# A change to a kernel

A Trainium2 kernel in Tile for eight cores. Each change is traced through the code before it is run; then its result is given, and at the end why.

## The inputs

From the reference program:

~~~python
kernel_name = 'mk_macaron_d1_jaxref_r8_39ad1c'
~~~

The reference program's inputs, by name, type and shape, before any split over the cores:

~~~text
L0_attn_x: bfloat16 [2, 1024, 128]
L0_attn_Wq: bfloat16 [128, 128]
L0_attn_Wk: bfloat16 [128, 128]
L0_attn_Wv: bfloat16 [128, 128]
L0_attn_Wb: bfloat16 [128, 4]
L0_attn_qc_w: bfloat16 [128, 4]
L0_attn_kc_w: bfloat16 [128, 4]
L0_attn_vc_w: bfloat16 [128, 4]
L0_attn_fir_s: bfloat16 [4, 32, 3]
L0_attn_fir_l: bfloat16 [4, 32, 31]
L0_attn_gW1: bfloat16 [640, 64]
L0_attn_gb1: bfloat16 [64]
L0_attn_gW2: bfloat16 [64, 4]
L0_attn_gb2: bfloat16 [4]
L0_attn_temp: bfloat16 [4]
L0_attn_eps_floor: bfloat16 [4, 4]
L0_attn_onorm_w: bfloat16 [32]
L0_attn_Wo: bfloat16 [128, 128]
L0_ffn_gate_w: bfloat16 [128, 8]
L0_ffn_gate_b: bfloat16 [8]
L0_ffn_w1: bfloat16 [8, 128, 512]
L0_ffn_b1: bfloat16 [8, 512]
L0_ffn_w2: bfloat16 [8, 512, 128]
L0_ffn_b2: bfloat16 [8, 128]
~~~

## The kernel

This version passes the check below. Parts that the changes do not touch are left out, as marked.

~~~python
import contextlib
import ml_dtypes
import numpy as np
import concourse.bass as bass
from concourse import mybir
from concourse.kernels.custom_comms.mesh import tile_mesh_allgather_device
A = mybir.ActivationFunctionType
O = mybir.AluOpType
X = mybir.AxisListType.X
f32 = mybir.dt.float32
bf = mybir.dt.bfloat16
GROUPS = [list(range(8))]
HALO = 33
NT = 256 + HALO
ND = 1
NM = 8 - ND
PDT = f32
def input_shard_spec():
    return {}
def _consts():
    i = np.arange(128)
    ident = np.eye(128)
# ... lines 23 to 27 left out
    amask = 1.0 * ((i[:, None] // 32 == i[None, :] // 32) & (i[:, None] <= i[None, :]))
# ... lines 29 to 52 left out
    cf = np.concatenate([ident, np.tile(np.arange(8)[None] / 16.0, (128, 1))], 1)
    core = np.zeros((8, 128, 8))
# ... lines 55 to 60 left out
def kernel(tc, ins, outs):
# ... lines 62 to 64 left out
    V, S, G, PE, SP = nc.vector, nc.scalar, nc.gpsimd, nc.tensor, nc.sync
# ... lines 66 to 72 left out
    with st:
# ... lines 74 to 76 left out
        def T(shape, dt, name):
            return sb.tile(shape, dt, name=name)
        def PS(name, dt=f32, tag="b", bufs=None):
            bufs = bufs or (3 if tag in "bh" else 2)
            return ps.tile([128, 512 if dt == f32 else 1024], dt, name=name, tag=tag, bufs=bufs)
        def after(i):
            return tc.issue_after(i.ins)
        NCB = cb_np.shape[1]
        NCF = cf_np.shape[1]
# ... lines 86 to 99 left out
        def ldw1(eng, e0, e1):
            eng.dma_start(out=w1[:, e0:e1, :], in_=W1[e0:e1].rearrange("e d h -> d e h"))
        def ldw2(eng, e0, e1):
            eng.dma_start(out=w2[:, e0:e1].rearrange("p e c d -> p e (c d)"), in_=W2[e0:e1].rearrange("e (p c) d -> p e (c d)", c=4))
# ... lines 104 to 130 left out
        core = T([128, 8], f32, "core")
        SP.dma_start(out=core[:], in_=cored[bass.ds(pid, 1), :, :].rearrange("o p k -> p (o k)"))
        off = [0]
        def cut(n, rows=128):
            ap = cb[:rows, off[0] : off[0] + n]
            off[0] += n
            return ap
        ident = cut(128)
        mmask = cut(128)
        amask = cut(128)
        p0 = cut(32)
        headm = cut(4)
# ... lines 143 to 147 left out
        rep64 = cr[:, 128:256]
        identf = cf[:, 0:128]
        iota8 = cf[:, 128:136]
        rowb = T([1, 128], bf, "rowb")
# ... lines 152 to 169 left out
        SP.dma_start(out=gw1x[:], in_=gW1[0:128, :])
        SP.dma_start(out=wb[:], in_=ins["L0_attn_Wb"][:, :])
        wo = T([128, 128], bf, "wo")
        SP.dma_start(out=wo[:], in_=ins["L0_attn_Wo"][:, :])
        eps5 = T([128, 1], f32, "eps5")
        V.memset(eps5[:], 1e-5)
        eps6 = T([128, 1], f32, "eps6")
        V.memset(eps6[:], 1e-6)
        mhalf = T([128, 4], f32, "mhalf")
        V.memset(mhalf[:], -0.5)
        one1 = T([1, 128], bf, "one1")
        V.memset(one1[:], 1.0)
        G.memset(ones, 1.0)
        warm = T([128, 512], bf, "warm")
        V.memset(warm[:], 0.0)
        hot = T([128, 512], bf, "hot")
        V.memset(hot[:], 0.5)
        S.preload_act_table(A.Sqrt)
        def dum(n, N=512):
            pwm = PS("pwm")
            for _ in range(n):
                i = PE.matmul(pwm[:, 0:N], lhsT=hot[:, 0:128], rhs=hot[:, 0:N], start=True, stop=True)
            return i
        dum(7)
        ev = T([128, 11, 64], bf, "ev")
        V.memset(ev[:, bass.ds(vpid, 3), :], 0.0)
        V.memset(ev[:, 0:3, :], 0.0)
        gw = T([128, 8], f32, "gw")
        pgc = PS("pgc", tag="h")
        PE.matmul(pgc[:, 0:8], lhsT=ones, rhs=gwb[:], start=True, stop=True)
        gb = T([128, 8], f32, "gb")
        identb = T([128, 128], bf, "identb")
        V.tensor_copy(identb[:], identf)
        b1 = T([128, 4, 8], f32, "b1")
        lnp = []
        def layernorm(nm, tiles, nt, gap=None):
            bs = T([128, nt, 6], f32, nm + "bs")
            mv = T([128, nt, 2], f32, nm + "mv")
            for t, (ap, P) in enumerate(tiles):
                V.bn_stats(bs[:P, t, :], ap)
                V.bn_aggr(mv[:P, t, :], bs[:P, t, :])
            rs = T([128, nt], f32, nm + "rs")
            sd = T([128, nt], f32, nm + "sd")
            lnp.append(S.activation(sd[:], mv[:, :, 1], A.Sqrt, bias=eps5[:]))
            if gap:
                gap()
            V.reciprocal(rs[:], sd[:])
            return mv, rs
        hbuf = {"f1": [T([128, 4, 384], bf, "f1h%d" % e) for e in range(ND + 1)], "f2": [T([128, 4, 256], bf, "f2h%d" % e) for e in range(ND + 1)]}
        for e in range(ND + 1):
            V.memset(hbuf["f1"][e][:, :, NT:384], 0.0)
        swt = {nm: [T([128, n], bf, nm + "swt%d" % k) for k in range(2)] for nm, n in (("f1", 384), ("f2", 256))}
        for nm in ("f1", "f2"):
            for k in range(2):
                G.memset(swt[nm][k][:], 0.0)
        def ffn(nm, xt, nt, acc, fin=None, mid=None):
            C_ = [0, 128, 256][:nt]
            N = 256 + (HALO if nt == 3 else 0)
            M = 128 * nt
            f1 = nt == 3
            B8 = [128, nt, 8]
            ptr = PS(nm + "ptr", bf if f1 else f32, tag="g")
            xf = T([128, M], f32, nm + "xf")
            for t in range(nt):
                PE.transpose(ptr[:, C_[t] : C_[t] + 128], xt[:, t, :], identb[:] if f1 else identf)
            S.activation(xf[:], ptr[:, :M], A.Copy)
            if f1:
                pt = PS("pt_b1", bf, tag="h")
                for c in range(4):
                    PE.transpose(pt[:, 8 * c : 8 * c + 8], b1c[:8, c, :], identb[:8, :8])
                pgb = PS("pgb", tag="h")
                PE.matmul(pgb[:, 0:8], lhsT=one1[:], rhs=gbb[:], start=True, stop=True)
                def gap():
                    V.scalar_tensor_tensor(gw[:], pgc[:, 0:8], -1.0 / 128, gwb[:], op0=O.mult, op1=O.add)
                    V.tensor_copy(gb[:], pgb[:, 0:8])
                    V.tensor_copy(b1[:].rearrange("p a b -> p (a b)"), pt[:, 0:32])
            mv, rs = layernorm(nm, [(xt[:, t, :], 128) for t in range(nt)], nt, gap if f1 else None)
            with after(lnp[-1]):
                S.preload_act_table(A.Gelu)
            pl = PS(nm + "pl", tag="g")
            for t in range(nt):
                PE.matmul(pl[:, 8 * t : 8 * t + 8], lhsT=xf[:, C_[t] : C_[t] + 128], rhs=gw[:], start=True, stop=True)
            dum(3 if f1 else 1)
            xq = T([128, nt, 128], bf, nm + "xq")
            ptq = PS(nm + "ptq", bf)
            xb = T([128, N], bf, nm + "xb")
            for t in range(nt):
                V.tensor_scalar(xq[:, t, :], xt[:, t, :], mv[:, t, 0:1], rs[:, t : t + 1], op0=O.subtract, op1=O.mult)
                P = min(128, N - C_[t])
                PE.transpose(ptq[:, C_[t] : C_[t] + P], xq[:P, t, :], identb[:P, :P])
            dum(2 if f1 else 1)
            if f1:
                mid[0]()
            lg = T(B8, f32, nm + "lg")
            for t in range(nt):
                V.scalar_tensor_tensor(lg[:, t, :], pl[:, 8 * t : 8 * t + 8], rs[:, t : t + 1], gb[:], op0=O.mult, op1=O.add)
            V.tensor_copy(xb[:], ptq[:, :N])
            m = T([128, nt], f32, nm + "m")
            V.tensor_reduce(m[:], lg[:], axis=X, op=O.max)
            cd = T(B8, f32, nm + "cd")
            for t in range(nt):
                V.scalar_tensor_tensor(cd[:, t, :], lg[:, t, :], m[:, t : t + 1], iota8, op0=O.is_lt, op1=O.max)
            ix = T([128, nt], f32, nm + "ix")
            V.tensor_reduce(ix[:], cd[:], axis=X, op=O.min)
            sel = T(B8, bf, nm + "sel")
            i = V.tensor_tensor(sel[:], iota8.unsqueeze(1).broadcast_to(B8), ix[:].unsqueeze(2).broadcast_to(B8), op=O.is_equal)
            dl = T(B8, f32, nm + "dl")
            V.tensor_tensor(dl[:], lg[:], m[:].unsqueeze(2).broadcast_to(B8), op=O.subtract)
            th = T(B8, f32, nm + "th")
            h_ = hbuf[nm]
            for c in range(4):
                p1 = PS(nm + "p1")
                PE.matmul(p1[:, :N], lhsT=w1c[:, 0, c, :], rhs=xb[:], start=True, stop=True)
                S.activation(h_[0][:, c, :N], p1[:, :N], A.Gelu, bias=b1[:, c, 0:1])
                if c == 1:
                    S.activation(th[:], dl[:], A.Tanh, scale=0.5)
            if f1:
                folds1()
            psl = PS(nm + "psl", bf, tag="g")
            for t in range(nt):
                PE.transpose(psl[:8, C_[t] : C_[t] + 128], sel[:, t, :], identb[:])
            selT = swt[nm][0]
            V.tensor_copy(selT[:8, :], psl[:8, :M])
            if f1:
                mid[1]()
            xm = T([128, NM, N], bf, nm + "xm")
            p1m = []
            def mask(e):
                pm = PS(nm + "pmk", tag="g")
                PE.matmul(pm[:, :N], lhsT=ee[:, e, :], rhs=selT[:, :N], start=True, stop=True)
                V.tensor_tensor(xm[:, e, :], xb[:], pm[:, :N], op=O.mult)
            for e in range(2):
                mask(e)
            for c in range(4):
                p1m.append(PS(nm + "p1m", tag="b" if c < 3 else "h"))
                PE.matmul(p1m[c][:, :N], lhsT=b1c[:, c, :], rhs=selT[:, :N], start=True, stop=False)
            den = T(B8, f32, nm + "den")
            ex = T(B8, f32, nm + "ex")
            sx = T([128, nt], f32, nm + "sx")
            wg = T(B8, f32, nm + "wg")
            wgq = T(B8, bf, nm + "wgq")
            wgT = swt[nm][1]
            for e in range(NM):
                if e + 2 < NM:
                    mask(e + 2)
                if e + 3 == NM:
                    V.tensor_scalar(den[:], th[:], -0.5, 0.5, op0=O.mult, op1=O.add)
                    V.reciprocal(den[:], den[:])
                    V.scalar_tensor_tensor(ex[:], th[:], 1.0, den[:], op0=O.add, op1=O.mult)
                    V.tensor_reduce(sx[:], ex[:], axis=X, op=O.add)
                    V.reciprocal(sx[:], sx[:])
                    V.tensor_tensor(wg[:], sel[:], sx[:].unsqueeze(2).broadcast_to(B8), op=O.mult)
                    V.tensor_tensor(wgq[:], sel[:], sx[:].unsqueeze(2).broadcast_to(B8), op=O.mult)
                for c in range(4):
                    PE.matmul(p1m[c][:, :N], lhsT=w1c[:, ND + e, c, :], rhs=xm[:, e, :], start=False, stop=e == NM - 1)
# ... lines 325 to 330 left out
            V.tensor_copy(wgT[:8, :], pw[:8, :M])
            order = (2, 0, 1) if f1 else (0, 1)
            def accum(p2s, ts, e0, e1):
                for e in range(e0, e1):
                    for p2, t in zip(p2s, ts):
                        ap = p2[:, 128 * (e - e0) : 128 * (e - e0) + 128]
                        if t == 2 and e:
                            yh = sb.tile([128, 128], f32, name=nm + "yh", tag="yh", bufs=4)
                            S.activation(yh[:], ap, A.Copy, scale=wg[:, t, e : e + 1])
                            G.tensor_tensor(acc[:, t, :], acc[:, t, :], yh[:], op=O.add)
                        else:
                            dst = fin if fin is not None and e == 7 else acc
                            V.scalar_tensor_tensor(dst[:, t, :], ap, wg[:, t, e : e + 1], acc[:, t, :], op0=O.mult, op1=O.add)
            pb2 = PS(nm + "pb2", tag="g")
            p2 = PS(nm + "p2", tag="h")
# ... lines 346 to 348 left out
            for t in order:
                PE.matmul(pb2[:, 128 * t : 128 * t + 128], lhsT=wgT[:, C_[t] : C_[t] + 128], rhs=b2[:], start=True, stop=True)
            V.tensor_tensor(acc[:].rearrange("p a b -> p (a b)"), xt[:].rearrange("p a b -> p (a b)"), pb2[:, 0:M], op=O.add)
            accum([p2[:, 128 * t : 128 * t + 128] for t in range(nt)], range(nt), 0, 1)
            for k, (a, b) in enumerate(((1, 3), (3, 5), (5, 7), (7, 8))):
# ... lines 354 to 380 left out
        gw2bd = T([128, 2, 2, 4], bf, "gw2bd")
        b2t = T([128, 4, 4], f32, "b2t")
        wop = T([128, 128], bf, "wop")
        def folds0():
            G.tensor_tensor(dg[:], identb[:].unsqueeze(1).broadcast_to([128, 12, 128]), cw[:].rearrange("p a b -> p (a b)").unsqueeze(2).broadcast_to([128, 12, 128]), op=O.mult)
        def folds1():
            cwx = T([128, 3, 512], bf, "cwx")
            for k in range(3):
                pk = PS("pfold", tag="h")
                PE.matmul(pk[:], lhsT=ones, rhs=dg[:, 4 * k : 4 * k + 4, :].rearrange("p a b -> p (a b)"), start=True, stop=True)
                S.activation(cwx[:, k, :], pk[:], A.Copy)
                G.tensor_tensor(wf[:, :, k, :], cwx[:, k, :].rearrange("p (a b) -> p a b", a=4), wqkv[:, k, :].unsqueeze(1).broadcast_to([128, 4, 128]), op=O.mult)
        def foldfd(a, b):
            G.tensor_tensor(fd[:, a:b], identb[:].unsqueeze(1).broadcast_to([128, b - a, 128]), fw[:, a:b].unsqueeze(2).broadcast_to([128, b - a, 128]), op=O.mult)
        wse = T([32, 64], bf, "wse")
        wde = T([4, 2, 64], bf, "wde")
        def folds2r():
            G.tensor_copy(rowd[:, 0, :].rearrange("p (a b) -> p a b", a=2), rowb[:, 0:64].unsqueeze(1).broadcast_to([1, 2, 64]))
            G.tensor_copy(rowd[:, 1, :].rearrange("p (a b) -> p a b", a=4), rowb[:, 88:120].unsqueeze(1).broadcast_to([1, 4, 32]))
            G.tensor_copy(gw1d[:], gw1x[:].unsqueeze(1).broadcast_to([128, 2, 64]))
# ... lines 401 to 419 left out
        def folds2a():
            pst, pso = pss_
            S.activation(wse[:], pst[:32, 256:320], A.Copy)
            S.activation(wde[:].rearrange("p a b -> p (a b)"), pst[:4, 320:448], A.Copy)
            S.activation(wbm[:], pst[:, 0:256].rearrange("p (a b) -> p a b", a=4), A.Copy)
            S.activation(sm4[:, 0:30], pso[:, 0:30], A.Copy)
        def folds2b():
            V.tensor_scalar(rt[:], sm4[:, 4:8], 0.2, 10.0, op0=O.max, op1=O.min)
            V.reciprocal(rt[:], rt[:])
            G.tensor_tensor(wst[:], wse[:].unsqueeze(1).broadcast_to([32, 4, 64]), sm.unsqueeze(2).broadcast_to([32, 4, 64]), op=O.mult)
            for q in range(2):
                G.tensor_tensor(wsd[:, q], wde[:, q : q + 1, :].broadcast_to([4, 4, 64]), sm[:4, :].unsqueeze(2).broadcast_to([4, 4, 64]), op=O.mult)
            for r in range(4):
                G.tensor_tensor(wbd[:, r], wbm[:, r : r + 1, :].broadcast_to([128, 4, 64]), headm.unsqueeze(2).broadcast_to([128, 4, 64]), op=O.mult)
            G.tensor_scalar(flr[:], sm4[:, 8:24], 1e-7, 0.1, op0=O.max, op1=O.min)
            G.memset(gw2bd[:], 0.0)
            for k in range(2):
                q = slice(64 * k, 64 * k + 64)
                for hf in range(2):
                    G.tensor_scalar(gw2bd[q, hf, k, :], gw2b[q, :], rt[q, 2 * hf + k : 2 * hf + k + 1], None, op0=O.mult)
            G.tensor_tensor(b2t[:], sm4[:, 0:4].unsqueeze(1).broadcast_to([128, 4, 4]), rt[:].unsqueeze(2).broadcast_to([128, 4, 4]), op=O.mult)
            G.tensor_scalar(wop[:], wo[:], sm4[:, 25:26], None, op0=O.mult)
        x1 = T([128, 3, 128], f32, "x1")
        def mid0():
            folds0()
        def mid1():
            foldfd(0, 8)
            foldfd(8, 16)
            folds2r()
            foldfd(16, 25)
        with tc.manual_schedule(engines={mybir.EngineType.PE, mybir.EngineType.Pool, mybir.EngineType.DVE}):
            ffn("f1", xin, 3, x1, mid=(mid0, mid1, lambda: None))
            foldfd(25, 34)
            folds2()
            dum(5)
            mv, rs = layernorm("a", [(x1[:, t, :], 128) for t in (2, 0, 1)], 3)
            with after(lnp[-1]):
                folds2a()
                S.preload_act_table(A.Silu)
            xnb = T([128, 3, 128], bf, "xnb")
            pa = PS("pa", bf)
            pah = PS("pah", bf)
            xT = T([128, NT], bf, "xT")
            for t in range(2):
                V.tensor_scalar(xnb[:, t, :], x1[:, t, :], mv[:, t + 1, 0:1], rs[:, t + 1 : t + 2], op0=O.subtract, op1=O.mult)
                PE.transpose(pa[:, 128 * t : 128 * t + 128], xnb[:, t, :], ident)
            V.tensor_scalar(xnb[:HALO, 2, :], x1[:HALO, 2, :], mv[:HALO, 0, 0:1], rs[:HALO, 0:1], op0=O.subtract, op1=O.mult)
            PE.transpose(pah[:, 0:HALO], xnb[:HALO, 2, :], ident[:HALO, :HALO])
            dum(2)
            V.tensor_copy(xT[:, HALO:].rearrange("c (p n) -> c n p", n=2), pa[:, 0:256].rearrange("c (n p) -> c n p", n=2))
            V.tensor_scalar(xT[:, 0:HALO], pah[:, 0:HALO], core[:, 0:1], None, op0=O.mult)
            folds2b()
        def zero(p, n):
            PE.matmul(p[:, 0:n], lhsT=warm[:, 0:128], rhs=warm[:, 0:n], start=True, stop=False, skip_group_check=True)
        def hb(ap):
            return ap.unsqueeze(2).broadcast_to([128, 4, 32])
        def hv(ap):
            return ap.rearrange("p (h d) -> p h d", h=4)
        def hv2(ap):
            return ap.rearrange("p t (h d) -> p t h d", h=4)
        def hb2(ap):
            return ap.unsqueeze(3).broadcast_to([128, 2, 4, 32])
        H4 = [slice(32 * h, 32 * h + 32) for h in range(4)]
        DG = [(r, (r + k) % 4) for k in range(4) for r in range(4)]
        with tc.manual_schedule(engines={mybir.EngineType.PE, mybir.EngineType.DVE, mybir.EngineType.Activation, mybir.EngineType.Pool}):
            NV = NT - 3
            qk = T([128, 2, 2, 128], f32, "qk")
            sq = T([128, 2, 2, 128], f32, "sq")
# ... lines 488 to 509 left out
            for t in range(2):
                V.tensor_tensor(sq[:, t], qk[:, t], qk[:, t], op=O.mult)
                V.tensor_reduce(ss[:, t, :], sq[:, t].rearrange("p a (h b) -> p (a h) b", b=32), axis=X, op=O.add)
                if t == 0:
                    V.tensor_scalar(bt[:], bt[:], 0.5, 0.5, op0=O.mult, op1=O.add)
            pf = PS("pf", tag="g")
            taps = [0]
            def fir(n):
                for j in range(taps[0], min(34, taps[0] + n)):
                    if j < 3:
                        PE.matmul(pf[:, 0:256], lhsT=fd[:, j, :], rhs=vT[:, 28 + j : 284 + j], start=j == 0, stop=j == 2)
                    else:
                        PE.matmul(pf[:, 256:512], lhsT=fd[:, j, :], rhs=vT[:, j - 3 : j + 253], start=j == 3, stop=j == 33)
                taps[0] = min(34, taps[0] + n)
# ... lines 524 to 529 left out
            zero(pgt, 512)
            pg_ = [pgt[:, 256 * hf : 256 * hf + 256] for hf in range(2)]
            fir(20)
            for hf in range(2):
                PE.matmul(pg_[hf], lhsT=gw1d[:].rearrange("p a b -> p (a b)"), rhs=xT[:, HALO:], start=False, stop=False, skip_group_check=True)
                PE.matmul(pg_[hf], lhsT=wbd[:, 3, 2 * hf : 2 * hf + 2, :].rearrange("p a b -> p (a b)"), rhs=vT[:, 30:286], start=False, stop=False, skip_group_check=True)
            S.activation(ss[:], ss[:], A.Sqrt, bias=eps6[:])
            rn = T([128, 2, 8], f32, "rn")
# ... lines 538 to 546 left out
            G.tensor_tensor(hv2(vb[:]), hv2(vt[:]), hb2(bt[:]), op=O.mult)
            kkT = T([128, 2, 2, 128], bf, "kkT")
            qT = T([128, 2, 128], bf, "qT")
            for q, src in enumerate((kn, kb)):
                pk = PS("pkT", bf)
                for t in range(2):
                    PE.transpose(pk[:, 128 * t : 128 * t + 128], src[:, t, :], ident)
                if q:
                    S.activation(kkT[:, q].rearrange("p b c -> p (b c)"), pk[:, 0:256], A.Copy)
                else:
                    V.tensor_copy(kkT[:, q].rearrange("p b c -> p (b c)"), pk[:, 0:256])
            V.tensor_tensor(hv2(qn[:]), hv2(qk[:, :, 0, :]), hb2(rn[:, :, 0:4]), op=O.mult)
            pq = PS("pqT", bf)
            for t in range(2):
                PE.transpose(pq[:, 128 * t : 128 * t + 128], qn[:, t, :], ident)
            S.activation(qT[:].rearrange("p a b -> p (a b)"), pq[:, 0:256], A.Copy)
            def xpand(E, dst, src):
                E.tensor_tensor(dst, src.unsqueeze(2).broadcast_to([128, 4, 4, 32]), headm.unsqueeze(1).unsqueeze(3).broadcast_to([128, 4, 4, 32]), op=O.mult)
            stt = T([128, 2, 4, 2, 4], f32, "stt")
            G.memset(stt[:], 1.0)
            bsq = T([128, 2, 4, 128], f32, "bsq")
            br = T([128, 2, 4, 128], bf, "br")
            knx = T([128, 2, 4, 4, 32], bf, "knx")
            for t in range(2):
                xpand(G, knx[:, t], hv(kn[:, t, :]))
            G.tensor_copy(br[:, :, 3, :], vt[:])
            z0 = T([128, 2, 2, 4, 64], bf, "z0")
            zz = [[z0[:, t]] + [T([128, 2, 4, 64], bf, "z%d_%d" % (t, k)) for k in range(1, 5)] for t in range(2)]
            amx = T([128, 2, 4, 128], bf, "amx")
            H2 = [slice(64 * r, 64 * r + 64) for r in range(2)]
            for h in range(4):
                pg = PS("pgm")
                pgv = pg[:, 0:256].rearrange("p (t a d) -> p t a d", a=2, t=2)
                for t in range(2):
                    for a in range(2):
                        for r in range(2):
                            PE.matmul(pgv[H2[r], t, a, :], lhsT=kkT[H4[h], a, t, H2[r]], rhs=kkT[H4[h], 1 - a, t, H2[r]], start=True, stop=True, tile_position=(32 * h, 64 * r))
                V.tensor_tensor(z0[:, :, :, h, :], pgv, mmask.rearrange("p (a d) -> p a d", a=2).unsqueeze(1).broadcast_to([128, 2, 2, 64]), op=O.mult)
            py = [PS("py%d" % t, tag="h") for t in range(2)]
            pyv = [p[:, 0:256].rearrange("p (h a d) -> p h a d", h=4, a=2) for p in py]
            for t in range(2):
                zero(py[t], 256)
                PE.matmul(pyv[t][:, :, 0, :], lhsT=ident, rhs=vb[:, t, :], start=False, stop=False, skip_group_check=True)
                PE.matmul(pyv[t][:, :, 1, :], lhsT=ident, rhs=kb[:, t, :], start=False, stop=False, skip_group_check=True)
            def gat(h):
                pg = PS("pgat")
                pav = pg[:, 0:256].rearrange("p (t d) -> p t d", t=2)
                for t in range(2):
                    PE.matmul(pav[:, t, :], lhsT=kkT[H4[h], 0, t, :], rhs=qT[H4[h], t, :], start=True, stop=True, tile_position=(32 * h, 0))
                return V.tensor_tensor(amx[:, :, h, :], pav, amask.unsqueeze(1).broadcast_to([128, 2, 128]), op=O.mult)
            fir(4)
            yb = [[T([128, 4, 2, 32], bf, "y%d_%d" % (t, k)) for k in range(6)] for t in range(2)]
            for t in range(2):
                S.activation(yb[t][0][:], pyv[t], A.Copy)
            for k in range(5):
                if k < 4:
                    for t in range(2):
                        z = zz[t][k]
                        zn = zz[t][k + 1]
                        pm = PS("pm")
                        pmv = pm[:, 0:512].rearrange("p (a h d) -> p a h d", a=2, h=4)
                        for a in range(2 if k < 3 else 1):
                            for h in range(4):
                                for r in range(2):
                                    PE.matmul(pmv[H2[r], a, h, :], lhsT=z[H2[r], 1 - a, h, :], rhs=z[H2[r], a, h, :], start=True, stop=True, tile_position=(64 * r, 64 * r))
                        if k == 3:
                            V.tensor_copy(zn[:, 0], pmv[:, 0])
                        elif t == 0:
                            V.tensor_copy(zn[:], pmv)
                        else:
                            S.activation(zn[:], pmv, A.Copy)
                for t in range(2):
                    z = zz[t][k]
                    for h in range(4):
                        for r in range(2):
                            PE.matmul(pyv[t][H2[r], h, :, :], lhsT=z[H2[r], 0, h, :], rhs=yb[t][k][H2[r], h, :, :], start=False, stop=k == 4, tile_position=(64 * r, 64 * r), skip_group_check=True)
                    if t == 0 and k == 4:
                        V.tensor_copy(yb[t][k + 1][:], pyv[t])
                    else:
                        S.activation(yb[t][k + 1][:], pyv[t], A.Copy)
                if k < 4:
                    fir(2)
                    amxl = gat(k)
                    if k == 0:
                        S.activation(bsq[:, :, 3, :], br[:, :, 3, :], A.Square)
                    elif k < 3:
                        V.tensor_reduce(stt[:, k - 1, 3, 0, :], hv(bsq[:, k - 1, 3, :]), axis=X, op=O.add)
                        V.tensor_reduce(stt[:, k - 1, 3, 1, :], hv(br[:, k - 1, 3, :]), axis=X, op=O.max)
            uw = [yb[t][5] for t in range(2)]
            fir(34)
            brT = T([128, 4, 256], bf, "brT")
            an = [T([128, 4, 32], bf, "an%d" % t) for t in range(2)]
            for t in range(2):
                pA = PS("pA")
                for h in range(4):
                    PE.matmul(pA[H4[h], 0:128], lhsT=uw[t][:, h, 1, :], rhs=knx[:, t, h].rearrange("p a b -> p (a b)"), start=True, stop=True)
                if t == 0:
                    V.tensor_scalar(an[t][:].rearrange("p a b -> p (a b)"), pA[:, 0:128], -1.0, None, op0=O.mult)
                else:
                    al = S.activation(an[t][:].rearrange("p a b -> p (a b)"), pA[:, 0:128], A.Copy, scale=-1.0)
            pw_ = PS("pw_")
# ... lines 648 to 652 left out
            def fill(r):
                if r == 0:
                    for t in range(2):
                        for h in range(4):
                            PE.matmul(pw_[H4[h], 128 * t : 128 * t + 128], lhsT=uw[t][:, h, 1, :], rhs=amx[:, t, h, :], start=True, stop=True)
                if r == 1:
                    zero(po, 256)
                    for h in range(4):
                        PE.matmul(pot_[H4[h], 0, :], lhsT=uw[0][:, h, 0, :], rhs=amx[:, 0, h, :], start=False, stop=False, skip_group_check=True)
                if r == 2:
                    for h in range(4):
                        PE.matmul(pot_[H4[h], 1, :], lhsT=uw[1][:, h, 0, :], rhs=amx[:, 1, h, :], start=False, stop=False, skip_group_check=True)
                    zero(pok, 256)
                if r == 3:
                    for t in range(2):
                        for h in range(4):
                            PE.matmul(ptk[:, t, H4[h]], lhsT=amx[:, t, h, :], rhs=uw[t][:, h, 0, :], start=False, stop=False, skip_group_check=True)
            S.activation(brT[:, 0:2, :].rearrange("p a b -> p (a b)"), pf[:], A.Copy)
            pS = PS("pS")
# ... lines 672 to 674 left out
            def red(t, k):
                src = (bsq, br)[k][:, t, 0:2, :].rearrange("p r (h d) -> p r h d", h=4)
                V.tensor_reduce(stt[:, t, 0:2, k, :], src, axis=X, op=(O.add, O.max)[k])
            pbr = PS("pbr", bf)
            for t in range(2):
# ... lines 680 to 682 left out
            for r in range(4):
                for t in range(2):
                    for h in range(4):
                        PE.matmul(pSv[H4[h], t, 32:64], lhsT=knx[:, t, h, r, :], rhs=uw[t][:, h, 0, :], start=False, stop=False, skip_group_check=True)
                for t in range(2):
                    for h in range(4):
                        if r == 0:
                            PE.matmul(pSv[H4[h], t, 0:32], lhsT=an[t][H4[h], r, :], rhs=p0[H4[h], :], start=False, stop=False, tile_position=(32 * h, 32 * h), skip_group_check=True)
                        else:
                            PE.matmul(pSv[H4[h], t, :], lhsT=an[t][H4[h], r, :], rhs=sk[r][H4[h], t, :], start=False, stop=r == 3, tile_position=(32 * h, 32 * h), skip_group_check=True)
# ... lines 693 to 744 left out
            for h in range(4):
                PE.matmul(pr1[H4[h], 0:128], lhsT=s4[H4[h], 0, 0:32], rhs=r1b[H4[h], :], start=True, stop=True, tile_position=(32 * h, 32 * h))
            S.activation(rT[:, 1, :], pr1[:, 0:128], A.Copy)
            S.activation(stt[:, :, :, 0, :], stt[:, :, :, 0, :], A.Sqrt)
            pss = PS("pss")
            for t in range(2):
                PE.transpose(pss[:32, 128 * t : 128 * t + 128], stt[:, t].rearrange("p a b c -> p (a b c)"), identf)
            stT = T([32, 256], bf, "stT")
            S.activation(stT[:], pss[:32, 0:256], A.Copy)
            def pgr(r):
                for hf in range(2):
                    PE.matmul(pg_[hf], lhsT=wbd[:, r, 2 * hf : 2 * hf + 2, :].rearrange("p a b -> p (a b)"), rhs=brT[:, r, :], start=False, stop=False, skip_group_check=True)
            em = T([128, 3, 64], bf, "em")
            V.tensor_tensor(em[:], ev[:, bass.ds(vpid, 3), :], core[:, 1:4].unsqueeze(2).broadcast_to([128, 3, 64]), op=O.mult)
            sj = em[:, 0, 32:64]
            for j in range(2):
                px = PS("px")
                PE.matmul(px[:, 0:32], lhsT=ident, rhs=em[:, j + 1, 32:64], start=True, stop=False, skip_group_check=True)
                for h in range(4):
                    PE.matmul(px[H4[h], 0:32], lhsT=em[H4[h], j + 1, 0:32], rhs=sj[H4[h]], start=False, stop=True, tile_position=(32 * h, 32 * h), skip_group_check=True)
                if j == 0:
                    sn = T([128, 32], bf, "sin0")
# ... lines 767 to 769 left out
            sbd_in = T([128, 4, 32], bf, "sbd_in")
            V.tensor_tensor(sbd_in[:], px[:, 0:32].unsqueeze(1).broadcast_to([128, 4, 32]), headm.unsqueeze(2).broadcast_to([128, 4, 32]), op=O.mult)
            sinb = sbd_in[:].rearrange("p a b -> p (a b)")
            PE.matmul(po[:, 0:256], lhsT=sinb, rhs=rT[:].rearrange("p a b -> p (a b)"), start=False, stop=True, skip_group_check=True)
# ... lines 774 to 778 left out
            mxd = T([128, 2, 4], f32, "mxd")
            V.tensor_reduce(mxd[:], hv2(ptk), axis=X, op=O.max)
            psd = PS("psd")
            PE.matmul(psd[:4, 0:256], lhsT=headm, rhs=sqT[:], start=True, stop=True)
            sdr = T([4, 256], f32, "sdr")
            i = S.activation(sdr[:], psd[:4, 0:256], A.Sqrt, scale=1.0 / 32)
            sdT = T([4, 256], bf, "sdT")
            V.tensor_scalar(sdT[:], sdr[:], 1e-4, None, op0=O.max)
            S.preload_act_table(A.Gelu)
            S.activation(br[:, :, 2, :], ptk, A.Copy)
            pmx = PS("pmx")
            for t in range(2):
                PE.transpose(pmx[:4, 128 * t : 128 * t + 128], mxd[:, t, :], identf)
            mdT = T([4, 256], bf, "mdT")
            V.tensor_copy(mdT[:], pmx[:4, 0:256])
            for hf in range(2):
                PE.matmul(pg_[hf], lhsT=wst[:, 2 * hf : 2 * hf + 2, :].rearrange("p a b -> p (a b)"), rhs=stT[:], start=False, stop=False, skip_group_check=True)
            for hf in range(2):
                PE.matmul(pg_[hf], lhsT=wbd[:, 2, 2 * hf : 2 * hf + 2, :].rearrange("p a b -> p (a b)"), rhs=brT[:, 2, :], start=False, stop=False, skip_group_check=True)
            for hf in range(2):
                PE.matmul(pg_[hf], lhsT=wsd[:, 1, 2 * hf : 2 * hf + 2, :].rearrange("p a b -> p (a b)"), rhs=mdT[:], start=False, stop=False, skip_group_check=True)
                PE.matmul(pg_[hf], lhsT=wsd[:, 0, 2 * hf : 2 * hf + 2, :].rearrange("p a b -> p (a b)"), rhs=sdT[:], start=False, stop=True, skip_group_check=True)
            hm = T([128, 2, 256], bf, "hm")
            for hf in range(2):
                S.activation(hm[:, hf, :], pg_[hf], A.Gelu, bias=gb1)
            plg = PS("plg")
            for t in range(2):
                for hf in range(2):
                    PE.matmul(plg[:, 16 * t + 8 * hf : 16 * t + 8 * hf + 8], lhsT=hm[:, hf, 128 * t : 128 * t + 128], rhs=gw2bd[:, hf].rearrange("p a b -> p (a b)"), start=True, stop=True)
            dum(14)
            l = T([128, 8, 4], f32, "l")
            V.tensor_tensor(l[:].rearrange("p (t h) r -> p t (h r)", t=2), plg[:, 0:32].rearrange("p (t c) -> p t c", t=2), b2t[:].rearrange("p a b -> p (a b)").unsqueeze(1).broadcast_to([128, 2, 16]), op=O.add)
            mx = T([128, 8], f32, "mx")
            def b4(ap):
                return ap.unsqueeze(2).broadcast_to([128, 8, 4])
            V.tensor_reduce(mx[:], l[:], axis=X, op=O.max)
            V.tensor_tensor(l[:], l[:], b4(mx[:]), op=O.subtract)
            th = T([128, 8, 4], f32, "th")
            i = S.activation(th[:], l[:], A.Tanh, scale=0.5)
            S.preload_act_table(A.Sqrt)
            den = T([128, 8, 4], f32, "den")
            V.tensor_scalar(den[:], th[:], -1.0, 1.0, op0=O.mult, op1=O.add)
            V.reciprocal(den[:], den[:])
            ex = T([128, 8, 4], f32, "ex")
            V.scalar_tensor_tensor(ex[:], th[:], 1.0, den[:], op0=O.add, op1=O.mult)
            sx = T([128, 8], f32, "sx")
            V.tensor_reduce(sx[:], ex[:], axis=X, op=O.add)
            fs = T([128, 8, 4], f32, "fs")
            V.tensor_tensor(fs[:].rearrange("p (t h) r -> p t h r", t=2), flr[:].rearrange("p (a b) -> p a b", a=4).unsqueeze(1).broadcast_to([128, 2, 4, 4]), sx[:].rearrange("p (t h) -> p t h", t=2).unsqueeze(3).broadcast_to([128, 2, 4, 4]), op=O.mult)
            V.tensor_tensor(ex[:], ex[:], fs[:], op=O.max)
            ws = T([128, 8], f32, "ws")
            V.tensor_reduce(ws[:], ex[:], axis=X, op=O.add)
            we = T([128, 8], f32, "we")
            V.scalar_tensor_tensor(we[:], ws[:], 1e-5, ws[:], op0=O.mult, op1=O.mult)
            om = T([128, 2, 4, 128], f32, "om")
            oo = T([128, 2, 128], f32, "oo")
            ot = T([128, 2, 2, 128], f32, "ot")
            o2 = T([128, 2, 128], f32, "o2")
            os_ = T([128, 2, 4], f32, "os")
            onn = T([128, 2, 128], bf, "onn")
            pot = PS("pot", bf)
            oT = T([128, 256], bf, "oT")
            pat = PS("pat")
            x2 = T([128, 2, 128], f32, "x2")
            def wmul(E, t, r0, r1):
                n = r1 - r0
                wv = ex[:, 4 * t : 4 * t + 4, r0:r1].rearrange("p h r -> p r h").unsqueeze(3).broadcast_to([128, n, 4, 32])
                E.tensor_tensor(om[:, t, r0:r1, :].rearrange("p r (h d) -> p r h d", h=4), br[:, t, r0:r1, :].rearrange("p r (h d) -> p r h d", h=4), wv, op=O.mult)
            wmul(G, 1, 0, 2)
            wmul(V, 0, 0, 4)
            V.tensor_tensor(ot[:, 0], om[:, 0, 0:2, :], om[:, 0, 2:4, :], op=O.add)
            V.tensor_tensor(oo[:, 0, :], ot[:, 0, 0, :], ot[:, 0, 1, :], op=O.add)
            wmul(V, 1, 2, 4)
            G.tensor_tensor(ot[:, 1, 0, :], om[:, 1, 0, :], om[:, 1, 1, :], op=O.add)
            V.tensor_tensor(ot[:, 1, 1, :], om[:, 1, 2, :], om[:, 1, 3, :], op=O.add)
            V.tensor_tensor(oo[:, 1, :], ot[:, 1, 0, :], ot[:, 1, 1, :], op=O.add)
            for t in range(2):
                S.activation(o2[:, t, :], oo[:, t, :], A.Square)
                V.tensor_reduce(os_[:, t, :], hv(o2[:, t, :]), axis=X, op=O.add)
            V.scalar_tensor_tensor(os_[:].rearrange("p a b -> p (a b)"), os_[:].rearrange("p a b -> p (a b)"), 1.0 / 32, we[:], op0=O.mult, op1=O.add)
            S.activation(os_[:], os_[:], A.Sqrt)
            V.reciprocal(os_[:], os_[:])
            for t in range(2):
                V.tensor_tensor(hv(onn[:, t, :]), hv(oo[:, t, :]), hb(os_[:, t, :]), op=O.mult)
                PE.transpose(pot[:, 128 * t : 128 * t + 128], onn[:, t, :], ident)
            V.tensor_copy(oT[:], pot[:, 0:256])
            for n in range(2):
                PE.matmul(pat[:, 128 * n : 128 * n + 128], lhsT=oT[:].rearrange("c (p n) -> c n p", n=2)[:, n, :], rhs=wop[:], start=True, stop=True)
            dum(1)
            V.tensor_tensor(x2[:].rearrange("p a b -> p (a b)"), pat[:, 0:256], x1[:, 0:2, :].rearrange("p a b -> p (a b)"), op=O.add)
        x3 = T([128, 2, 128], f32, "x3")
        fin = T([128, 2, 128], bf, "fin")
        with tc.manual_schedule(engines={mybir.EngineType.PE, mybir.EngineType.DVE}):
            ffn("f2", x2, 2, x3, fin)
        fing = T([128, 8, 256], bf, "fing")
        tile_mesh_allgather_device(tc, fing[:], fin[:].rearrange("p a b -> p (a b)"), "R P F -> S P R F", replica_groups=GROUPS)
        ov = out.rearrange("(r p n) d -> p r (n d)", r=8, p=128)
        for k in range(4):
            (SP if k % 2 else S).dma_start(out=ov[:, 2 * k : 2 * k + 2, :], in_=fing[:, 2 * k : 2 * k + 2, :])
~~~

## The check

Each version is built for the chip and then run in the instruction-level simulator with its race detector on. The run must end, and the outputs must be finite and agree with the reference within bounds. A version can fail by a data race, a semaphore race, a deadlock, NaN or inf, wrong values, a read of memory that it has not written, or a refusal by the build. The simulator fills memory that was never written with NaN and refuses most reads of bytes that still belong to an earlier tile. Tile gives a tile its slot at its first write; tiles of one tag take their slots in the order in which the code first writes them, while other ready work may be reordered; a deadlock over slots is found when the kernel is built.

## Change 1, to the kernel above

~~~diff
--- before.py
+++ after.py
@@ -182,6 +182,8 @@
         G.memset(ones, 1.0)
         warm = T([128, 512], bf, "warm")
         V.memset(warm[:], 0.0)
+        onesf = T([1, 128], f32, "onesf")
+        V.memset(onesf[:], 1.0)
         hot = T([128, 512], bf, "hot")
         V.memset(hot[:], 0.5)
         S.preload_act_table(A.Sqrt)
@@ -246,10 +248,13 @@
             mv, rs = layernorm(nm, [(xt[:, t, :], 128) for t in range(nt)], nt, gap if f1 else None)
             with after(lnp[-1]):
                 S.preload_act_table(A.Gelu)
+            if not f1:
+                dum(2, 256)
             pl = PS(nm + "pl", tag="g")
             for t in range(nt):
                 PE.matmul(pl[:, 8 * t : 8 * t + 8], lhsT=xf[:, C_[t] : C_[t] + 128], rhs=gw[:], start=True, stop=True)
-            dum(3 if f1 else 1)
+            if f1:
+                dum(3)
             xq = T([128, nt, 128], bf, nm + "xq")
             ptq = PS(nm + "ptq", bf)
             xb = T([128, N], bf, nm + "xb")
@@ -257,7 +262,7 @@
                 V.tensor_scalar(xq[:, t, :], xt[:, t, :], mv[:, t, 0:1], rs[:, t : t + 1], op0=O.subtract, op1=O.mult)
                 P = min(128, N - C_[t])
                 PE.transpose(ptq[:, C_[t] : C_[t] + P], xq[:P, t, :], identb[:P, :P])
-            dum(2 if f1 else 1)
+            dum(2 if f1 else 1, 512 if f1 else 256)
             if f1:
                 mid[0]()
             lg = T(B8, f32, nm + "lg")
@@ -288,6 +293,7 @@
             psl = PS(nm + "psl", bf, tag="g")
             for t in range(nt):
                 PE.transpose(psl[:8, C_[t] : C_[t] + 128], sel[:, t, :], identb[:])
+            dum(2, 256)
             selT = swt[nm][0]
             V.tensor_copy(selT[:8, :], psl[:8, :M])
             if f1:
@@ -469,6 +475,10 @@
             V.tensor_copy(xT[:, HALO:].rearrange("c (p n) -> c n p", n=2), pa[:, 0:256].rearrange("c (n p) -> c n p", n=2))
             V.tensor_scalar(xT[:, 0:HALO], pah[:, 0:HALO], core[:, 0:1], None, op0=O.mult)
             folds2b()
+        def hold(ap):
+            pwm = PS("pwm")
+            n = ap.shape[-1]
+            PE.matmul(pwm[:, 0:n], lhsT=identf, rhs=ap, start=True, stop=True)
         def zero(p, n):
             PE.matmul(p[:, 0:n], lhsT=warm[:, 0:128], rhs=warm[:, 0:n], start=True, stop=False, skip_group_check=True)
         def hb(ap):
@@ -575,6 +585,8 @@
             amx = T([128, 2, 4, 128], bf, "amx")
             H2 = [slice(64 * r, 64 * r + 64) for r in range(2)]
             for h in range(4):
+                if h == 2:
+                    fir(2)
                 pg = PS("pgm")
                 pgv = pg[:, 0:256].rearrange("p (t a d) -> p t a d", a=2, t=2)
                 for t in range(2):
@@ -588,13 +600,13 @@
                 zero(py[t], 256)
                 PE.matmul(pyv[t][:, :, 0, :], lhsT=ident, rhs=vb[:, t, :], start=False, stop=False, skip_group_check=True)
                 PE.matmul(pyv[t][:, :, 1, :], lhsT=ident, rhs=kb[:, t, :], start=False, stop=False, skip_group_check=True)
+            pgat = [PS("pgat", tag="h" if k == 0 else "b") for k in range(2)]
+            for h in range(4):
+                for t in range(2):
+                    PE.matmul(pgat[h // 2][:, 256 * (h % 2) + 128 * t : 256 * (h % 2) + 128 * t + 128], lhsT=kkT[H4[h], 0, t, :], rhs=qT[H4[h], t, :], start=True, stop=True, tile_position=(32 * h, 0))
             def gat(h):
-                pg = PS("pgat")
-                pav = pg[:, 0:256].rearrange("p (t d) -> p t d", t=2)
-                for t in range(2):
-                    PE.matmul(pav[:, t, :], lhsT=kkT[H4[h], 0, t, :], rhs=qT[H4[h], t, :], start=True, stop=True, tile_position=(32 * h, 0))
-                return V.tensor_tensor(amx[:, :, h, :], pav, amask.unsqueeze(1).broadcast_to([128, 2, 128]), op=O.mult)
-            fir(4)
+                pav = pgat[h // 2][:, 256 * (h % 2) : 256 * (h % 2) + 256].rearrange("p (t d) -> p t d", t=2)
+                V.tensor_tensor(amx[:, :, h, :], pav, amask.unsqueeze(1).broadcast_to([128, 2, 128]), op=O.mult)
             yb = [[T([128, 4, 2, 32], bf, "y%d_%d" % (t, k)) for k in range(6)] for t in range(2)]
             for t in range(2):
                 S.activation(yb[t][0][:], pyv[t], A.Copy)
@@ -626,7 +638,7 @@
                         S.activation(yb[t][k + 1][:], pyv[t], A.Copy)
                 if k < 4:
                     fir(2)
-                    amxl = gat(k)
+                    gat(k)
                     if k == 0:
                         S.activation(bsq[:, :, 3, :], br[:, :, 3, :], A.Square)
                     elif k < 3:
@@ -802,17 +814,18 @@
             for hf in range(2):
                 S.activation(hm[:, hf, :], pg_[hf], A.Gelu, bias=gb1)
             plg = PS("plg")
+            PE.matmul(plg[:, 0:32], lhsT=onesf[:], rhs=b2t[0:1].rearrange("p a b -> p (a b)").unsqueeze(1).broadcast_to([1, 2, 16]), start=True, stop=False, skip_group_check=True)
             for t in range(2):
                 for hf in range(2):
-                    PE.matmul(plg[:, 16 * t + 8 * hf : 16 * t + 8 * hf + 8], lhsT=hm[:, hf, 128 * t : 128 * t + 128], rhs=gw2bd[:, hf].rearrange("p a b -> p (a b)"), start=True, stop=True)
-            dum(14)
+                    PE.matmul(plg[:, 16 * t + 8 * hf : 16 * t + 8 * hf + 8], lhsT=hm[:, hf, 128 * t : 128 * t + 128], rhs=gw2bd[:, hf].rearrange("p a b -> p (a b)"), start=False, stop=True, skip_group_check=True)
+            dum(6)
             l = T([128, 8, 4], f32, "l")
-            V.tensor_tensor(l[:].rearrange("p (t h) r -> p t (h r)", t=2), plg[:, 0:32].rearrange("p (t c) -> p t c", t=2), b2t[:].rearrange("p a b -> p (a b)").unsqueeze(1).broadcast_to([128, 2, 16]), op=O.add)
+            lp = plg[:, 0:32].rearrange("p (h r) -> p h r", r=4)
             mx = T([128, 8], f32, "mx")
             def b4(ap):
                 return ap.unsqueeze(2).broadcast_to([128, 8, 4])
-            V.tensor_reduce(mx[:], l[:], axis=X, op=O.max)
-            V.tensor_tensor(l[:], l[:], b4(mx[:]), op=O.subtract)
+            V.tensor_reduce(mx[:], lp, axis=X, op=O.max)
+            V.tensor_tensor(l[:], lp, b4(mx[:]), op=O.subtract)
             th = T([128, 8, 4], f32, "th")
             i = S.activation(th[:], l[:], A.Tanh, scale=0.5)
             S.preload_act_table(A.Sqrt)
@@ -823,6 +836,8 @@
             V.scalar_tensor_tensor(ex[:], th[:], 1.0, den[:], op0=O.add, op1=O.mult)
             sx = T([128, 8], f32, "sx")
             V.tensor_reduce(sx[:], ex[:], axis=X, op=O.add)
+            hold(sx[:])
+            dum(4)
             fs = T([128, 8, 4], f32, "fs")
             V.tensor_tensor(fs[:].rearrange("p (t h) r -> p t h r", t=2), flr[:].rearrange("p (a b) -> p a b", a=4).unsqueeze(1).broadcast_to([128, 2, 4, 4]), sx[:].rearrange("p (t h) -> p t h", t=2).unsqueeze(3).broadcast_to([128, 2, 4, 4]), op=O.mult)
             V.tensor_tensor(ex[:], ex[:], fs[:], op=O.max)
@@ -852,19 +867,24 @@
             G.tensor_tensor(ot[:, 1, 0, :], om[:, 1, 0, :], om[:, 1, 1, :], op=O.add)
             V.tensor_tensor(ot[:, 1, 1, :], om[:, 1, 2, :], om[:, 1, 3, :], op=O.add)
             V.tensor_tensor(oo[:, 1, :], ot[:, 1, 0, :], ot[:, 1, 1, :], op=O.add)
+            hold(oo[:, 0, 0:8])
+            dum(4)
             for t in range(2):
                 S.activation(o2[:, t, :], oo[:, t, :], A.Square)
                 V.tensor_reduce(os_[:, t, :], hv(o2[:, t, :]), axis=X, op=O.add)
             V.scalar_tensor_tensor(os_[:].rearrange("p a b -> p (a b)"), os_[:].rearrange("p a b -> p (a b)"), 1.0 / 32, we[:], op0=O.mult, op1=O.add)
             S.activation(os_[:], os_[:], A.Sqrt)
+            hold(os_[:].rearrange("p a b -> p (a b)"))
+            dum(2, 256)
             V.reciprocal(os_[:], os_[:])
             for t in range(2):
                 V.tensor_tensor(hv(onn[:, t, :]), hv(oo[:, t, :]), hb(os_[:, t, :]), op=O.mult)
                 PE.transpose(pot[:, 128 * t : 128 * t + 128], onn[:, t, :], ident)
+            dum(2, 256)
             V.tensor_copy(oT[:], pot[:, 0:256])
             for n in range(2):
                 PE.matmul(pat[:, 128 * n : 128 * n + 128], lhsT=oT[:].rearrange("c (p n) -> c n p", n=2)[:, n, :], rhs=wop[:], start=True, stop=True)
-            dum(1)
+            dum(3, 256)
             V.tensor_tensor(x2[:].rearrange("p a b -> p (a b)"), pat[:, 0:256], x1[:, 0:2, :].rearrange("p a b -> p (a b)"), op=O.add)
         x3 = T([128, 2, 128], f32, "x3")
         fin = T([128, 2, 128], bf, "fin")
~~~

### Trace

1. The diff, hunk by hunk.
 - Setup: new SBUF tile `onesf` [1,128] f32, set to 1.0 by VectorE.
 - `ffn`: filler `dum` calls move or change width; a new `dum(2, 256)` comes after the `psl` transposes. Each takes a "b" PSUM tile.
 - `hold(ap)`: an fp32 matmul of `identf` with `ap` into a "b" tile.
 - `fir(2)` at h == 2 of the `pgm` loop; `fir(4)` removed.
 - `gat`: the four per-head "b" tiles become two tiles, `pgat[0]` (tag "h") and `pgat[1]` (tag "b"), two heads in each; all eight matmuls move ahead of the k loop.
 - `plg`: the bias goes in by a matmul; the four products become `start=False`; VectorE reads PSUM directly through `lp`; `dum(14)` becomes `dum(6)`.
 - The tail: `hold` and `dum` calls around the softmax and the norm.

2. `onesf`: `V.memset(onesf[:], 1.0)` precedes its only reader by far, and Tile orders the read after the write. It is 512 bytes per partition, so a space sum is skipped.

3. Fillers in `ffn`. `dum` writes a `pwm` tile and nothing reads it, so its slot is released when its last matmul ends. Does the new one after `psl` starve `p1m`? In the "b" tag, the four `p1` tiles come first, then `pwm`, then three `p1m` tiles. `pwm` is fifth on three slots, so it needs only the `p1` of c = 0 or 1, which the ScalarE Gelu releases without needing later PE work. `p1m` then waits for Gelu reads and for `pwm`. No cycle. In f2 the `dum(2, 256)` before `pl` comes after the transposes of `xt`, which wait for `x2` and hence for the read of `pat`. Widths 256 and 512 fit one bank, and `hot` has 512 columns.

4. `fir` counts. Before: 20 + 4 + 4·2 = 32, then `fir(34)` finishes 2. After: 20 + 2 + 8 = 30, then `fir(34)` does j = 30..33. The stop at j == 33 is still issued, and `taps[0]` caps at 34. The `fir(2)` at h == 2 issues j = 20, 21 into `pf[:, 256:512]`, whose group was opened at j == 3. `foldfd(25, 34)` was traced before this block, so `fd` is filled. Closed.

5. Slots for `pgat`. "h" has three slots: `py[0]`, `py[1]`, then `pgat[0]`. `pgat[0]` is freed after `gat(1)`. `pgat[1]` is in "b" from its first write until `gat(3)` at k = 3. Could the `pm` tiles deadlock behind it? For k = 0..3 there are two `pm` tiles per trip; with one slot held, two remain. The `pm` for t = 0 is drained by `V.tensor_copy` and that for t = 1 by ScalarE, before `gat(k)` in VectorE's order. A strictly circular assignment would make a `pm` of k = 1 wait on `gat(2)`, which stands behind it; but slots are allocated from the free pool, so a drained `pm` slot serves. At k = 3 both `pm` tiles are released ahead of `gat(3)`. No cycle appears.

6. `pgat` indices. h = 0: columns 0..255 of `pgat[0]`; h = 1: 256..511; h = 2: 0..255 of `pgat[1]`; h = 3: 256..511. `gat(h)` reads `pgat[h // 2]` at `256 * (h % 2)`, and `rearrange("p (t d) -> p t d", t=2)` matches the 128·t layout. Each matmul uses `start=True`, and first_mm clears bits only, so finished columns of the neighbouring head keep their data. Nothing accumulates there. Values would be right if every write landed.

7. How do the writes share the bank? `PE.matmul(pgat[h // 2][...], lhsT=kkT[H4[h], 0, t, :], rhs=qT[H4[h], t, :], ..., tile_position=(32 * h, 0))`. K is 32 rows starting at 32·h, and M is 128, so the output covers all four quadrants. The sequence is:
 - h=0, t=0: row tile 0, `pgat[0]` columns 0..127
 - h=0, t=1: row tile 0, columns 128..255
 - h=1, t=0: row tile 32, columns 256..383
 - h=1, t=1: row tile 32, columns 384..511
 - h=2: row tile 64, `pgat[1]`; h=3: row tile 96, `pgat[1]`.
 So h=0,t=1 and h=1,t=0 stand next to each other on PE, with different row tiles, one bank and the same quadrants. Is there anything between them? No instruction, no wait and no semaphore: the operands `kkT` and `qT` are ready for both, and the pool tile is the same.

8. Does queue order suffice? The Trainium skill, PSUM page, states that different row tiles cannot access the same bank at once, that software must synchronise them, and that two TensorE writes from different row tiles of one tiling mode into one bank × quadrant raise `PSUM_COLLISION` at four or more fp32 columns; here there are 128. The tensor engine page states that matmuls in different row groups start about 4 ns apart and run concurrently, so the two streams of 128 columns overlap. Tile gives two TensorE instructions queue order only, which does not cover row tiles. Nothing orders these writes.

9. Is the same pattern elsewhere in the printed code, so that the reading could be wrong? The removed `gat` took a fresh `PS("pgat")` per head: one row tile per bank. `pgm` likewise uses one tile per h, with row tile 32·h only. `pyv[t][H2[r], ...]` has row tiles 64·r, but its outputs lie in different quadrants. `pSv[H4[h], ...]`, `px[H4[h], ...]` and `pr1[H4[h], ...]` put each row tile in its own quadrant. Only the new `pgat` puts two row tiles of one tiling mode into the same bank and quadrants. The suspicion stands, for both tiles.

10. `plg`. The first matmul has lhsT [1,128] f32 and rhs [1,2,16] f32 read with a zero step, 32 columns; it sets the bits of columns 0..31. The four bf16 products have `start=False` and accumulate on disjoint 8-column slices. Column 16t + 8hf + 4k + r matches `b2t` at 4h + r with h = 2hf + k. Row 0 of `b2t` replaces per-token rows; partitions of `l` are tokens and the same `rt` scales `gw2bd` by input row, so uniform rows are expected. The filling of `sm4` is in the left-out part of `folds2`, and no guess is made. `V.tensor_tensor(l[:], lp, b4(mx[:]))` has one PSUM input, which is legal.

11. `hold` operands. `identf` is f32 and so are `sx` [128,8], `oo[:, 0, 0:8]` and `os_` viewed as [128,8]; each is written just before its `hold`. The `os_` hold follows the Sqrt and reads before the in-place reciprocal, a dependency Tile tracks. While `pot` and `pat` are live in "b", the `pwm` tiles still have a slot, and nothing reads them.

12. Weighing. Slots, tap counts, bias layout and filler matmuls trace clean. The new `pgat` packing places adjacent, unordered matmuls of row tiles 0 and 32, then 64 and 96, in one bank and the same quadrants, which counts as a PSUM bank conflict. It is there on every schedule, since PE order is fixed by the manual schedule. The forecast is a data race reported at the `pgat` matmuls; the remaining doubt is whether the detector models row tiles.

Verdict before the run: it fails with a data race (chance of passing: 20 in 100).

### Result

The version failed with a data race.

~~~text
concourse.bass_interp.WorkerRaceCondition: Worker process crashed during simulation: 1 (exit code 1), 2 (exit code 1), 3 (exit code 1), 4 (exit code 1), 5 (exit code 1), 6 (exit code 1), 7 (exit code 1), 8 (exit code 1)
Worker 1 raised bass_rust.PsumBankConflict: PSUM bank conflict (core 0): PE WRITE(pgat_780) and the earlier PE WRITE(pgat_780) both use PSUM bank 4, partitions 0-31, and nothing orders them: the earlier instruction is PE instruction #527 and engine PE is only synchronized with PE instructions through #459. PSUM collision: two Tensor Engine matmuls from different row tiles (stationary operands at SBUF partitions 0 and 32, tiling mode 32x128) write the same PSUM bank quadrant (partitions 0-127 and 0-127) without ordering. The PE array runs different row tiles of one tiling mode concurrently; on  [cut]
Prior Instruction I-783 :  PE Matmult out=[dt.float32@pgat_780_set+128:[[512, 128], [1, 128]]] in=[dt.bfloat16@qT_698_set+128:[[256, 32], [1, 128]], dt.bfloat16@kkT_697_set+128:[[512, 32], [1, 128]]] start_tensor_calc=True stop_tensor_calc=True tile_size=(32, 128) tile_position=(0, 0) ldweights=False  layer=timed_kernel
Current Instruction I-784 :  PE Matmult out=[dt.float32@pgat_780_set+256:[[512, 128], [1, 128]]] in=[dt.bfloat16@qT_698_set+8192:[[256, 32], [1, 128]], dt.bfloat16@kkT_697_set+16384:[[512, 32], [1, 128]]] start_tensor_calc=True stop_tensor_calc=True tile_size=(32, 128) tile_position=(32, 0) ldweights=False  layer=timed_kernel
Prior Instruction Traceback:
File "kernel.py", line 606, in kernel
PE.matmul(pgat[h // 2][:, 256 * (h % 2) + 128 * t : 256 * (h % 2) + 128 * t + 128], lhsT=kkT[H4[h], 0, t, :], rhs=qT[H4[h], t, :], start=True, stop=True, tile_position=(32 * h, 0))
~~~

## Trying a fix

Steps 7 and 8 found this: I-783 is h=0, t=1 and I-784 is h=1, t=0, row tiles 0 and 32, both in `pgat_780`, bank 4. The repair must put another engine's wait between heads sharing a bank; alternating the two tiles by head parity does so.

~~~diff
--- before.py
+++ after.py
@@ -602,10 +602,14 @@
                 PE.matmul(pyv[t][:, :, 1, :], lhsT=ident, rhs=kb[:, t, :], start=False, stop=False, skip_group_check=True)
             pgat = [PS("pgat", tag="h" if k == 0 else "b") for k in range(2)]
-            for h in range(4):
+            def gmm(h):
                 for t in range(2):
-                    PE.matmul(pgat[h // 2][:, 256 * (h % 2) + 128 * t : 256 * (h % 2) + 128 * t + 128], lhsT=kkT[H4[h], 0, t, :], rhs=qT[H4[h], t, :], start=True, stop=True, tile_position=(32 * h, 0))
+                    PE.matmul(pgat[h % 2][:, 128 * t : 128 * t + 128], lhsT=kkT[H4[h], 0, t, :], rhs=qT[H4[h], t, :], start=True, stop=True, tile_position=(32 * h, 0))
+            for h in range(2):
+                gmm(h)
             def gat(h):
-                pav = pgat[h // 2][:, 256 * (h % 2) : 256 * (h % 2) + 256].rearrange("p (t d) -> p t d", t=2)
+                pav = pgat[h % 2][:, 0:256].rearrange("p (t d) -> p t d", t=2)
                 V.tensor_tensor(amx[:, :, h, :], pav, amask.unsqueeze(1).broadcast_to([128, 2, 128]), op=O.mult)
+                if h < 2:
+                    gmm(h + 2)
             yb = [[T([128, 4, 2, 32], bf, "y%d_%d" % (t, k)) for k in range(6)] for t in range(2)]
             for t in range(2):
~~~

Heads 0 and 1 now write different banks. Heads 2 and 3 rewrite the columns that `gat(0)` and `gat(1)` read, so PE waits for VectorE, which waited for the earlier row tile. `pgat[0]` keeps its "h" slot until `gat(2)`, with no printed "h" tile first written in between; `pgat[1]` is held as before. The later, never yet simulated part, chiefly the `plg` bias with its left-out `sm4`, is the larger remaining risk. Chance of passing: 86 in 100.

The patched version passed the check.

The run confirms that no race is left at `pgat` and that `plg` and the tail, simulated for the first time, pass; it tests no hunk alone, and the patched version was not run on a chip. The patch cures the fault, but gives up issuing heads 2 and 3 ahead of the k loop. "must" is too strong: a tile per head would do. Parity alone orders nothing; `gmm(h + 2)` after `gat(h)` does. `sm4` is not left out: `folds2a` prints its filling from `pso`.

## Why change 1 failed

The deciding rule is on the PSUM page of the Trainium skill and in the message: different row tiles of one tiling mode may not write one bank × quadrant at the same time, and software must order them. Disjoint columns do not help. A chip would be harmed too: the skill records error 1004 for such writes at this width.

In the kernel before the change, `gat` took a fresh `PS("pgat")` per head. Tiles live together had separate banks. The four heads had only the three "b" slots, so a bank could serve a second head, but only after the VectorE read that freed its slot.

The trace in hindsight. Steps 7 and 8 decided it. Step 5 is false in two phrases. Its circular case has a `pm` of k = 1 wait on `gat(2)`, but the slot of `pgat[1]` is freed only by `gat(3)`, as the step itself says earlier. It also has the t = 1 `pm` tile drained "by ScalarE" for all of k = 0..3, but at k = 3 both drains are `V.tensor_copy(zn[:, 0], pmv[:, 0])`. They still stand ahead of `gat(3)`, so step 5's statement about k = 3 and its conclusion hold. Step 10 is false where it puts the filling of `sm4` in left-out lines: `folds2a` prints `S.activation(sm4[:, 0:30], pso[:, 0:30], A.Copy)`, and only the writing of `pso` is not printed. Step 11 says that each operand is written just before its `hold`; four instructions stand between the writing of `oo[:, 0, :]` and its `hold`, which changes nothing, since Tile orders the read after the write. The first result settles the doubt whether the detector models row tiles; the patched version's pass bears out step 12 on slots, tap counts, bias layout and fillers as far as the check reaches.

To carry over. When matmuls of one tiling mode with different row `tile_position` values are packed into one PSUM tile, check whether their outputs share a bank and quadrant with no wait between them; disjoint columns and PE queue order do not separate them.
